# A change to a kernel

A Trainium2 kernel in raw Bass. Each change is traced through the code before it is run; then its result is given, and at the end why.

## The inputs

The reference program's inputs, by name, type and shape:

~~~text
x: float32 [3125, 256]
src: int32 [53125]
dst: int32 [53125]
L0_gnn_w: float32 [1]
L0_gnn_W1: float32 [64, 256]
L0_gnn_W2: float32 [32, 64]
L0_gnn_W3: float32 [256, 32]
L0_mix_Wq: float32 [256, 256]
L0_mix_Wkv: float32 [512, 256]
L0_mix_Wproj: float32 [256, 256]
L0_mix_bproj: float32 [256]
L0_ffn_router_w: float32 [8, 256]
L0_ffn_w1: float32 [8, 256, 256]
L0_ffn_b1: float32 [8, 256]
L0_ffn_w2: float32 [8, 256, 256]
L0_ffn_b2: float32 [8, 256]
~~~

## The kernel

This version passes the check below. Parts that the changes do not touch are left out, as marked.

~~~python
from contextlib import ExitStack
import concourse.bass as bass
import concourse.mybir as mybir
from concourse.alu_op_type import AluOpType as ALU
F32, F16, BF16 = mybir.dt.float32, mybir.dt.float16, mybir.dt.bfloat16
F32R = mybir.dt.float32r
I32, U32 = mybir.dt.int32, mybir.dt.uint32
ACT = mybir.ActivationFunctionType
AX_X = mybir.AxisListType.X
N, D = 3125, 256
NE = 53125
TP = 125
NT = N // TP
J = 5
G = NT // J
EC = NE // TP
P = 128
H1, H2 = 64, 32
NX = 8
HD = 32
NH = D // HD
EPS = 1e-5
MAGIC = 12582912.0
# ... lines 24 to 30 stand in the diff
GT = TP // W
CODE = 16384
KW = 126
BLOCKS = [(0, 4), (4, 8), (8, 12), (12, 16), (16, 20), (20, 24), (24, 25)]
NBLK = len(BLOCKS)
HALF_TILES = 12
MC = 31
ROUT = [(0, 2), (2, 7), (7, 12), (12, 17), (17, 22), (22, 25)]
NR = len(ROUT)
BEHIND = 3
# ... lines 41 to 51 stand in the diff
    codes = nc.dram_tensor("codes", (NE, 1), F32, kind="Internal").ap()
    xs = nc.dram_tensor("xs", (RR + (P - TP) * NT, ROW), F32, kind="Internal").ap()
    xs_next = nc.dram_tensor("xs_next", (RR, WIDE), F32, kind="Internal").ap()
    with ExitStack() as ctx:
        def sb(name, shape, dt=F32):
            return ctx.enter_context(nc.sbuf_tensor(name, shape, dt))
        def sem(name):
            return ctx.enter_context(nc.semaphore(name))
        bank = [ctx.enter_context(nc.psum_tensor(f"bank{i}", [P, 512], F32)) for i in range(8)]
        agg = bank[0:3]
        lg_ps = bank[3]
        m0, m1, h0, h1 = bank[4:8]
        y0, y1, spare = bank[0:3]
        spread_ps, mix_ps = h0, h1
        ctx_ps = (lg_ps[:, CTX0:CTX0 + D + 1], spare[:, 0:D + 1])
        setup_ps = m1
        den_ps = h0[0:TP, CB:CB + NH]
        by_token = [y0[0:TP, 0:D], y1[0:TP, 0:D], spare[0:TP, 0:D], y0[0:TP, D:2 * D], y1[0:TP, D:2 * D]]
        pos_ps = h1
        xt_ps, hid_ps, y_ps = (y0, y1), (m0, m1), (h0, h1)
        class Region:
            def __init__(self, name, words):
                self.t, self.at, self.words = sb(name, [P, words]), 0, words
            def restart(self, at=0):
                self.at = at
                return self
            def take(self, rows, n, dt=F32):
                words = n if dt in (F32, I32) else (n + 1) // 2
                v = self.t[0:rows, self.at:self.at + words]
                self.at += words
                assert self.at <= self.words
                return v if dt == F32 else v.bitcast(dt)[:, 0:n]
        rows = sb("rows", [P, NT, ROW])
        xb = rows[0:TP, :, 0:D]
# ... lines 86 to 105 left out
        assert r.at <= adjT_at + NT * P
# ... lines 107 to 109 left out
        assert r.at <= adjT_at - 2
# ... lines 111 to 114 left out
        x2 = r.take(TP, 3 * J * D).rearrange("p (s j d) -> p s j d", s=3, j=J)
# ... lines 116 to 118 left out
        to_row = r.take(P, NCH, I32)
        past = r.take(1, 2 * MC * NX).rearrange("p (r c x) -> p r c x", r=2, c=MC)
        passed_by = r.take(1, MC * NX).rearrange("p (c x) -> p c x", c=MC)
# ... lines 122 to 127 stand in the diff
        spill_t = r.take(TP, NT + 1, BF16)[:, 0:NT]
        spill_dst = r.take(TP, 1, I32)
        spill_rhs = r.take(TP, N + 1, BF16)[:, 0:N]
# ... lines 131 to 167 left out
        ones = sb("ones", [TP, P])
# ... lines 169 to 171 left out
        iota_x = sb("iota_x", [TP, J, NX])
# ... lines 173 to 175 left out
        epsc = sb("epsc", [TP, 1])
        warm = sb("warm", [TP, 1])
        ones16 = sb("ones16", [P, P], BF16)
        before = sb("before", [TP, TP], BF16)
        token_of = sb("token_of", [TP, NT])
        base = sb("base", [TP, 2 * NX])
        null = sb("null", [P, WIDE])
# ... lines 183 to 189 left out
        list_row = sb("list_row", [1, 2, NX + 1])
# ... lines 191 to 210 left out
        ksum = sb("ksum", [P, 2])
        ksum_of = sb("ksum_of", [P, 2, NH])
        den = sb("den", [TP, 2, 2 * NH])
# ... lines 214 to 236 stand in the diff
        ends = sb("ends", [1, 2, NX])
        expert_i = sb("expert_i", [1, 2 * MC], I32)
        row_of = sb("row_of", [1, 2 * MC], I32)
        need_of = sb("need_of", [1, MC], I32)
        edges_in, z_in, gnn_in, q_in, kv_in, mix_in, ffn_in = map(sem, (
            "edges_in", "z_in", "gnn_in", "q_in", "kv_in", "mix_in", "ffn_in"))
        x_in = [sem(f"x_in{g}") for g in range(G)]
        pool_set, pool_step, iotas_set, eps_set, dve_step, act_step = map(sem, (
            "pool_set", "pool_step", "iotas_set", "eps_set", "dve_step", "act_step"))
        stats_done, std_done, shift_done, xn_done, xn_added, bp_added = map(sem, (
            "stats_done", "std_done", "shift_done", "xn_done", "xn_added", "bp_added"))
        t1_ready, t1_copied, zk_ready, z_copied, q_read, q_ready, k_read = map(sem, (
            "t1_ready", "t1_copied", "zk_ready", "z_copied", "q_read", "q_ready", "k_read"))
        k_done, qp_done, ctx_used, ctx_ready, ctx_copied, ksum_done, ctx_turned, ctx_back = map(sem, (
            "k_done", "qp_done", "ctx_used", "ctx_ready", "ctx_copied", "ksum_done", "ctx_turned", "ctx_back"))
        heads_ready, heads_masked, mout_ready, mout_done = map(sem, (
            "heads_ready", "heads_masked", "mout_ready", "mout_done"))
        zstep, zparts_done, ztab_stored = map(sem, ("zstep", "zparts_done", "ztab_stored"))
        codes_done, codes_stored, diag_done, first_ready, row_done, rows_landed, start_done = map(sem, (
            "codes_done", "codes_stored", "diag_done", "first_ready", "row_done", "rows_landed", "start_done"))
        wins_landed = [sem(f"wins_landed{b}") for b in range(NB)]
        rows_in = [sem(f"rows_in{b}") for b in range(NB)]
        value_done, held_done, held_ready, turned, keys_done, spill_known = map(sem, (
            "value_done", "held_done", "held_ready", "turned", "keys_done", "spill_known"))
        pad_zeroed, wident_done, koh_done, loh_done, chunk_ready, adj_done = map(sem, (
            "pad_zeroed", "wident_done", "koh_done", "loh_done", "chunk_ready", "adj_done"))
        turned_in = [sem(f"turned_in{s}") for s in range(2)]
        summed, agg_ready = map(sem, ("summed", "agg_ready"))
        den_ready, den_inv, widened, den_spread, qn_done, mix_ready, mix_added = map(sem, (
            "den_ready", "den_inv", "widened", "den_spread", "qn_done", "mix_ready", "mix_added"))
        spill_copied, spill_landed, spill_step, spill_ready, spill_summed = map(sem, (
            "spill_copied", "spill_landed", "spill_step", "spill_ready", "spill_summed"))
        h1_done, h1_dve, g2_ready, h2_act, h2_dve = map(sem, ("h1_done", "h1_dve", "g2_ready", "h2_act", "h2_dve"))
        w_in, b2_in, b2_step, b2_done, rows_set, null_set, nulls_stored = map(sem, (
            "w_in", "b2_in", "b2_step", "b2_done", "rows_set", "null_set", "nulls_stored"))
        g3_ready, x2_done, stats2_done, var2_done, std2_done, shift2_done, tk_done = map(sem, (
            "g3_ready", "x2_done", "stats2_done", "var2_done", "std2_done", "shift2_done", "tk_done"))
        t3_ready, tkT_done, lg_ready, lg_read, diff_done, ex_done, oh_done, pos_ready, pos_read = map(sem, (
# ... lines 275 to 280 stand in the diff
        xt_ready, xT_done, w_copied, hid_ready, gelu_done, y_ready, ys_done = map(sem, (
            "xt_ready", "xT_done", "w_copied", "hid_ready", "gelu_done", "y_ready", "ys_done"))
        passed, restored, below_done = sem("passed"), sem("restored"), sem("below_done")
# ... lines 284 to 288 left out
        def quad_of(tile):
            g = [lo <= tile < hi for lo, hi in ROUT].index(True)
            j = tile - ROUT[g][0]
            return slice(j % 3 * H2, (j % 3 + 1) * H2), max(2 * g - 1, 0) + j // 3
        def copies_to(g):
            return sum(3 if hi - lo == J else 2 for lo, hi in ROUT[:g])
        def h2_at(lo, hi, step=1):
            return h2T.rearrange("p (s n) -> p s n", n=TP)[:, lo:hi:step, :]
        def ps_at(ps, lo, hi, step=1):
            return ps[:, 0:4 * TP].rearrange("p (s n) -> p s n", n=TP)[:, lo:hi:step, :]
# ... lines 299 to 307 left out
        def _(sp):
            def load_x(g):
                tiles = a["x"].rearrange("(g t p) d -> g p t d", p=TP, g=G)[g]
                sp.dma_start(xb[0:112, g * J:(g + 1) * J, :], tiles[0:112]).then_inc(x_in[g], 16)
                sp.dma_start(xb[112:TP, g * J:(g + 1) * J, :], tiles[112:TP]).then_inc(x_in[g], 16)
            for g in range(3):
                load_x(g)
            sp.dma_start(src, a["src"].rearrange("(p c) -> p c", p=TP)).then_inc(edges_in, 16)
            sp.dma_start(dst[:], a["dst"].rearrange("(p c) -> p c", p=TP)).then_inc(edges_in, 16)
            for g in range(3, G):
                load_x(g)
            sp.dma_start(wself[:], a["w"].rearrange("(a b) -> a b", a=1).to_broadcast([TP, 1])).then_inc(gnn_in, 16)
            sp.dma_start(w2g[0:H1, :], a["W2T"]).then_inc(gnn_in, 16)
            sp.dma_start(w2g[H1:2 * H1, :], a["W2T"]).then_inc(gnn_in, 16)
            for q in range(3):
                sp.dma_start(w3g[q * H2:(q + 1) * H2, :], a["W3T"]).then_inc(gnn_in, 16)
            sp.dma_start(b2own[:], a["b2"].rearrange("e (q f) -> (e q) f", f=NX * D // P)).then_inc(b2_in, 16)
            sp.dma_start(bp[:], a["bp"].rearrange("(a d) -> a d", a=1).to_broadcast([TP, D])).then_inc(mix_in, 16)
            sp.dma_start(wp[:], a["WpT"].rearrange("(k p) h -> p k h", p=P)).then_inc(mix_in, 16)
            sp.wait_ge(codes_done, 1)
            sp.dma_start(codes.rearrange("(p c) a -> p (c a)", p=TP), code).then_inc(codes_stored, 16)
            sp.dma_start(rw[:], a["rT"].rearrange("(k p) h -> p k h", p=P)).then_inc(ffn_in, 16)
            sp.wait_ge(null_set, 1)
            sp.dma_start(rows[TP:P, :, :], null[0:P - TP, 0:ROW].rearrange("p (a d) -> p a d", a=1).to_broadcast(
                [P - TP, NT, ROW])).then_inc(spare_rows, 16)
            for to, w in ((xs, ROW), (xs_next, WIDE)):
                sp.dma_start(to[NX * CAP:RR, :].rearrange("(b p) d -> p b d", p=P),
                             null[:, 0:w].rearrange("p (a d) -> p a d", a=1).to_broadcast([P, NULLS, w])
                             ).then_inc(nulls_stored, 16)
            sp.wait_ge(keys_done, 2)
            sp.wait_ge(codes_stored, 16)
            for k in range(2):
                for at, name in ((k * D, "w1"), ((2 + k) * D, "w2")):
                    sp.dma_start(w_all[:, :, at:at + D], a[name].rearrange("e (k p) f -> k p e f", p=P)[k]
                                 ).then_inc(w_in, 16)
            sp.dma_start(w_all[:, :, 4 * D:WROW], a["b1T"].rearrange("p (e k) -> p e k", e=NX)).then_inc(w_in, 16)
            sp.wait_ge(b2_step, 5)
            sp.wait_ge(rows_set, 3)
            for s in range(3):
                sp.dma_start(b2all[s:s + 1, :, :].rearrange("a e d -> a (e d)"), b2part[:, s, :]).then_inc(b2_done, 16)
            sp.wait_ge(xn_done, NT)
            sp.wait_ge(ctx_used, NT)
            for t in range(NT):
                sp.wait_ge(adj_done, NBLK * (t + 1))
                if t >= 2:
                    sp.wait_ge(summed, t - 1)
                sp.dma_start_transpose(adjT[:, t % 2, :, :], adj[:, t % 2, :, :]).then_inc(turned_in[t % 2], 16)
# ... lines 355 to 361 stand in the diff
                    sp.wait_ge(added[c % XB], c // XB * 16)
                if c < MC:
                    sp.dma_start(xch[:, c % XB, 0:ROW], xs[bass.ds(at, P), :]).then_inc(xch_in[c % XB], 16)
                else:
                    sp.wait_ge(landed, sp.value_load(need_of[0:1, c - MC:c - MC + 1], min_val=1, max_val=MC))
                    sp.dma_start(xch[:, c % XB, :], xs_next[bass.ds(at, P), :]).then_inc(xch_in[c % XB], 16)
            sp.wait_ge(table_done, 1)
            sp.wait_ge(nulls_stored, (2 + 2 * NX) * 16)
            sp.wait_ge(sent, NT * 16)
            for c in range(NCH):
                load_chunk(c)
            for s in range(XB):
                sp.wait_ge(added[s], len(range(s, NCH, XB)) * 16)
        @block.gpsimd
        def _(pool):
            nc.gpsimd.memset(epsc[:], EPS).then_inc(eps_set, 1)
# ... lines 378 to 384 left out
            nc.gpsimd.memset(before[:], 1.0).then_inc(rows_set, 1)
            nc.gpsimd.memset(null[:, 0:D], 0.0)
            nc.gpsimd.memset(null[:, ROW:WIDE], 0.0)
            nc.gpsimd.memset(null[:, D:ROW], NOWHERE).then_inc(null_set, 1)
            nc.gpsimd.memset(b2all[:], 0.0).then_inc(rows_set, 1)
            nc.gpsimd.memset(rows[0:TP, :, D:ROW], 0.0).then_inc(rows_set, 1)
            pool.wait_ge(pool_step, 2)
            nc.gpsimd.affine_select(out=ident[:], in_=ident[:], compare_op=ALU.not_equal, fill=1.0, base=0,
                                    pattern=[[-1, P]], channel_multiplier=1).then_inc(pool_set, 1)
# ... lines 394 to 397 left out
            nc.gpsimd.iota(iota16[:], [[1, P]], base=0, channel_multiplier=0,
                           allow_small_or_imprecise_dtypes=True)
            nc.gpsimd.iota(iota_x[:], [[0, J], [1, NX]], base=0, channel_multiplier=0,
                           allow_small_or_imprecise_dtypes=True).then_inc(iotas_set, 1)
            blocks = same_head[:].rearrange("p (b c) -> p b c", c=HD)
            nc.gpsimd.affine_select(out=blocks, in_=blocks, compare_op=ALU.is_ge, fill=0.0, base=0,
                                    pattern=[[-HD, P // HD], [0, HD]], channel_multiplier=1).then_inc(pool_step, 1)
            pool.wait_ge(pool_step, 3)
            nc.gpsimd.affine_select(out=blocks, in_=blocks, compare_op=ALU.is_ge, fill=0.0, base=HD - 1,
                                    pattern=[[HD, P // HD], [0, HD]], channel_multiplier=-1)
# ... lines 408 to 410 left out
            def set_tables():
                pool.wait_ge(rows_set, 3)
                nc.gpsimd.affine_select(out=before[:], in_=before[:], compare_op=ALU.is_gt, fill=0.0, base=0,
                                        pattern=[[1, TP]], channel_multiplier=-1)
# ... lines 415 to 421 stand in the diff
                nc.gpsimd.iota(chunk_of[:], [[1, MC]], base=0, channel_multiplier=0,
                               allow_small_or_imprecise_dtypes=True)
                nc.gpsimd.iota(list_row[:, :, NX], [[0, 2]], base=NX * CAP + NULLS * P - MC * P, channel_multiplier=0,
                               allow_small_or_imprecise_dtypes=True)
                nc.gpsimd.iota(chunk_row[:], [[P, MC]], base=0, channel_multiplier=0,
                               allow_small_or_imprecise_dtypes=True).then_inc(rows_set, 1)
                pool.wait_ge(rows_set, 4)
                nc.gpsimd.tensor_copy(rows[0:TP, :, D], token_of[:]).then_inc(rows_set, 1)
            def keep(t):
                pool.wait_ge(xn_done, t + 1)
                nc.gpsimd.tensor_scalar(xb[:, t, :], xb[:, t, :], rstd1[:, t:t + 1], shift[:, t:t + 1], ALU.mult,
                                        ALU.add).then_inc(xn_added, 1)
            def split_z(g):
# ... lines 435 to 438 left out
                nc.gpsimd.tensor_tensor(zr[:], z[:, here, :], zparts[:, here, 0, :], ALU.subtract).then_inc(zstep, 1)
# ... lines 440 to 442 left out
                nc.gpsimd.tensor_tensor(zparts[:, here, 2, :], zr[:], zparts[:, here, 1, :],
                                        ALU.subtract).then_inc(zparts_done, 1)
# ... lines 445 to 474 left out
            for t in range(NT):
# ... lines 476 to 479 left out
                nc.gpsimd.tensor_copy(wide[:, t % 2, :].rearrange("p (h a) -> p h a", a=HD),
                                      heads.to_broadcast([TP, NH, HD])).then_inc(widened, 1)
# ... lines 482 to 484 left out
                nc.gpsimd.tensor_tensor(xb[:, t, :], xb[:, t, :], bp[:], ALU.add).then_inc(bp_added, 1)
# ... lines 486 to 505 left out
            def send(t):
                nc.gpsimd.indirect_dma_start(xs, bass.IndirectOffsetOnAxis(slot_i[:, t, 0:1], 0),
                                             rows[:, t, :], None).then_inc(sent, 16)
# ... lines 509 to 514 stand in the diff
            def hand_on(c):
                pool.wait_ge(ys_done, c + 1)
                nc.gpsimd.indirect_dma_start(xs_next, bass.IndirectOffsetOnAxis(to_row[:, c:c + 1], 0),
                                             xch[:, c % XB, :], None, bounds_check=RR - 1, oob_is_err=False
                                             ).then_inc(added[c % XB], 16)
            def write_rows(c):
                pool.wait_ge(ys_done, c + 1)
                nc.gpsimd.indirect_dma_start(out, bass.IndirectOffsetOnAxis(to_row[:, c:c + 1], 0),
                                             xch[:, c % XB, PART:WIDE], None, bounds_check=N - 1, oob_is_err=False
# ... lines 524 to 536 left out
        def _(act):
# ... lines 538 to 543 left out
            nc.scalar.activation(std[:, 0:J], mv[:, 0:J, 1], ACT.Sqrt, bias=epsc[:]).then_inc(std_done, 1)
# ... lines 545 to 550 left out
            def read_projections(t):
                s = t % 2
                act.wait_ge(zk_ready, t + 1)
                nc.scalar.copy(z[:, t, :], (y0, y1)[s][0:TP, 0:H1]).then_inc(z_copied, 1)
# ... lines 555 to 557 left out
                nc.scalar.activation(rk[:, s, :], (y0, y1)[s][0:TP, H1:H1 + D], ACT.Relu).then_inc(k_read, 1)
# ... lines 559 to 563 left out
            def store_chunks(n):
# ... lines 565 to 572 left out
                to = adj[:, t % 2, :, 0:TP].rearrange("p t (c u) -> p c t u", u=W)[:, lo:hi, :, :]
# ... lines 574 to 576 left out
            for t in range(NT):
                if t in (1, 8):
                    lo, hi = (J, 3 * J) if t == 1 else (3 * J, NT)
                    act.wait_ge(stats_done, 2 if t == 1 else 3)
                    nc.scalar.activation(std[:, lo:hi], mv[:, lo:hi, 1], ACT.Sqrt, bias=epsc[:]).then_inc(std_done, 1)
# ... lines 582 to 596 left out
            nc.scalar.activation(h2_at(0, 3)[0:64], ps_at(m0, 0, 3)[0:64], ACT.Relu)
            nc.scalar.activation(h2_at(1, 2)[64:96], ps_at(m0, 1, 2)[64:96], ACT.Relu).then_inc(h2_act, 1)
            act.wait_ge(g2_ready, 3)
# ... lines 600 to 609 stand in the diff
                for j in range(hi - lo):
                    nc.scalar.activation(xb[:, lo + j, :], x2[:, g % 3, j, :], ACT.Identity,
                                         scale=rstd2[:, g % 2, j:j + 1], bias=shift2[:, g % 2, j:j + 1]).then_inc(tk_done, 1)
            def copy_tokens(g):
                n = ROUT[g][1] - ROUT[g][0]
# ... lines 615 to 618 left out
                for k, ps in enumerate((m0, m1)):
                    nc.scalar.copy(tkT[:, g % 2, k, 0:wide], ps[:, 0:wide]).then_inc(tkT_done, 1)
                if n == J:
                    nc.scalar.copy(tkT[:, g % 2, :, 4 * TP:5 * TP], h0[:, 0:CB].rearrange("p (k n) -> p k n", k=2)
                                   ).then_inc(tkT_done, 1)
# ... lines 624 to 627 left out
            for g in range(NR):
# ... lines 629 to 631 left out
                act.wait_ge(diff_done, g + 1)
# ... lines 633 to 651 left out
            def restore(c):
                s = c % XB
                nc.scalar.activation(xch[:, s, PART:WIDE], xch[:, s, 0:D], ACT.Identity,
                                     scale=xch[:, s, SPAN:SPAN + 1], bias=xch[:, s, MEAN:MEAN + 1]).then_inc(restored, 1)
# ... lines 656 to 665 left out
        def _(dve):
# ... lines 667 to 680 left out
            def shifts(t0, t1, n):
# ... lines 682 to 684 left out
                nc.vector.scalar_tensor_tensor(shift[:, t0:t1], mv[:, t0:t1, 0], -1.0, rstd[:, t0:t1], ALU.mult,
                                               ALU.mult).then_inc(shift_done, 1)
                dve.wait_ge(shift_done, n)
            def normalize(t):
                if t >= 4:
                    dve.wait_ge(ctx_used, t - 3)
                nc.vector.tensor_scalar(xn[:, t % 4, 0:D], xb[:, t, :], rstd[:, t:t + 1], shift[:, t:t + 1],
                                        ALU.mult, ALU.add).then_inc(xn_done, 1)
# ... lines 693 to 712 left out
            def finish_codes():
# ... lines 714 to 716 left out
                nc.vector.tensor_scalar(diag, ident[0:TP, 0:TP], gid[:, 0:1], None, ALU.mult).then_inc(diag_done, 1)
            def find_rows():
# ... lines 719 to 721 left out
                first = setup_ps[0:TP, 0:TP].rearrange("p (a n) -> p a n", a=1).to_broadcast([TP, NB, TP])
# ... lines 723 to 738 left out
            def read_windows(second):
                if not second:
                    for b in range(NB):
                        dve.wait_ge(wins_landed[b], 16)
                    nc.vector.tensor_tensor(
                        value, win, group_code[:].rearrange("p (b a) -> p b a", a=1).to_broadcast([TP, NB, P]),
                        ALU.subtract).then_inc(value_done, 1)
                else:
                    dve.wait_ge(value_done, 1)
                    flat = "p b n -> p (b n)"
# ... lines 749 to 753 left out
            def make_keys(second):
# ... lines 755 to 762 left out
                got = setup_ps[:, 0:n]
# ... lines 764 to 872 left out
            def divide(t):
# ... lines 874 to 876 left out
                nc.vector.tensor_tensor(qn[:, t % 2, :], spread_ps[:, 0:CB], qp_all[:, t, :],
                                        ALU.mult).then_inc(qn_done, 1)
# ... lines 879 to 892 left out
            with dve.If(dve.value_load(spill[0:1, 0:1], min_val=0, max_val=1) > 0):
                dve.wait_ge(summed, NT)
                with dve.Fori(0, EC) as c:
# ... lines 896 to 901 left out
                    nc.vector.tensor_tensor(
                        spill_rhs.rearrange("p (t l) -> p t l", t=NT),
                        spill_l.rearrange("p (a l) -> p a l", a=1).to_broadcast([TP, NT, TP]),
                        spill_t.rearrange("p (t a) -> p t a", a=1).to_broadcast([TP, NT, TP]), ALU.mult
                    ).then_inc(spill_ready, 1)
                dve.wait_ge(spill_summed, EC)
            def relu(to, got):
                return nc.vector.tensor_scalar(to, got, 0.0, None, ALU.max)
            dve.wait_ge(agg_ready, 1)
            relu(h1T[:, 2 * 4 * TP:3 * 4 * TP], agg[2][:, 0:4 * TP])
            relu(h1T[0:H1, 3 * 4 * TP:3 * 4 * TP + TP], lg_ps[0:H1, 0:TP]).then_inc(h1_dve, 1)
# ... lines 913 to 919 left out
            def chain(ins):
                link(ins)
            def add_graph(g):
                lo, hi = ROUT[g]
# ... lines 924 to 940 stand in the diff
                n = hi - lo
# ... lines 942 to 954 stand in the diff
                dve.wait_ge(lg_read, g + 1)
                for j in range(n):
# ... lines 957 to 974 stand in the diff
                return per_token[:, 0:n].rearrange("p (n a) -> p n a", a=1).to_broadcast([TP, n, 2])
            def weigh(g):
                lo, hi = ROUT[g]
                n = hi - lo
                dve.wait_ge(ex_done, g + 1)
                nc.vector.tensor_tensor(first[:, 0:n, :], first[:, 0:n, :], of_both(ex, n), ALU.max)
                chain(nc.vector.tensor_scalar(exs[:, 0:n], ex[:, 0:n], 1.0, None, ALU.add))
# ... lines 982 to 1004 stand in the diff
            for g in range(NR):
                if g + 1 < NR:
                    scale(g + 1)
                choose(g)
                if g + 2 < NR:
                    add_graph(g + 2)
                weigh(g)
# ... lines 1012 to 1020 stand in the diff
                last = nc.vector.tensor_tensor(upto[:, r2, :, :], up_to[:], nch[:, r2:r2 + 1, :].to_broadcast([1, NX, NX]),
                                               ALU.mult)
            chain(last)
            chain(nc.vector.tensor_reduce(ends[:], upto[:], AX_X, ALU.add))
            for r2 in range(2):
                last = nc.vector.tensor_tensor(past[:, r2, :, :], ends[:, r2:r2 + 1, :].to_broadcast([1, MC, NX]),
                                               chunk_of[:].rearrange("p (c a) -> p c a", a=1).to_broadcast([1, MC, NX]),
                                               ALU.is_le)
            chain(last)
            nc.vector.tensor_tensor(passed_by, past[:, 1, :, :], ends[:, 0:1, :].to_broadcast([1, MC, NX]), ALU.mult)
            chain(nc.vector.tensor_reduce(expert_f[:], past[:], AX_X, ALU.add))
            chain(nc.vector.tensor_reduce(need[:], passed_by, AX_X, ALU.max))
            nc.vector.tensor_scalar(need_of[:], need[:], 1.0, None, ALU.max)
            chain(nc.vector.scalar_tensor_tensor(list_row[:, :, 0:NX], ends[:], -float(P), list_row[:, :, 0:NX],
                                                 ALU.mult, ALU.add))
            chain(nc.vector.tensor_tensor(to_next[:], list_row[:, :, 1:NX + 1], list_row[:, :, 0:NX], ALU.subtract))
            for r2 in range(2):
# ... lines 1038 to 1058 left out
            def weigh_rows(c):
# ... lines 1060 to 1065 left out
                nc.vector.scalar_tensor_tensor(xch[:, s, PART:WIDE], y_ps[c % 2][:, 0:D], xch[:, s, weight:weight + 1],
                                               xch[:, s, PART:WIDE], ALU.mult, ALU.add).then_inc(ys_done, 1)
# ... lines 1068 to 1075 left out
        def _(pe):
# ... lines 1077 to 1080 left out
            def keep_clock(ps, n):
                for _ in range(n):
                    nc.tensor.matmul(ps[:], ones16[:], zeros[:], start=True, stop=True)
# ... lines 1084 to 1171 left out
            def add_up(t, i):
# ... lines 1173 to 1183 left out
                if i == 3:
                    first, end = rows_of(t)
                    to = agg[(t % HALF_TILES) // 4][first:end, (t % 4) * TP:(t % 4 + 1) * TP] if t < NT - 1 else \
# ... lines 1187 to 1267 left out
            zero(lg_ps[:, 0:TP], False).then_inc(agg_ready, 1)
# ... lines 1269 to 1271 left out
            def graph2(ps, tiles, first):
                for t in tiles:
                    half, end = rows_of(t)
                    q, at = quad_of(t)
                    to = 2 if t == NT - 1 else at - first
# ... lines 1277 to 1286 left out
            def graph3(g):
                lo, hi = ROUT[g]
                pe.wait_ge(h2_act, 1 if g < 3 else 2)
                if g >= 2:
                    pe.wait_ge(h2_dve, 1 if g < NR - 1 else 2)
                if g >= 1:
                    pe.wait_ge(x2_done, lo)
                for t in range(lo, hi):
                    q, at = quad_of(t)
                    nc.tensor.matmul(by_token[t - lo], h2T[q, at * TP:(at + 1) * TP], w3g[q, :],
                                     start=True, stop=True).then_inc(g3_ready, 1)
            def transpose_tokens(g):
# ... lines 1299 to 1302 left out
                else:
                    pe.wait_ge(tkT_done, copies_to(g))
                pe.wait_ge(tk_done, hi)
                for j in range(hi - lo):
                    for k in range(2):
                        ps = (m0, m1)[k][:, j * TP:(j + 1) * TP] if j < 4 else h0[:, k * TP:(k + 1) * TP]
                        last = nc.tensor.transpose(ps, xb[:, lo + j, k * P:(k + 1) * P], ident[0:TP, 0:TP])
                last.then_inc(t3_ready, 1)
            def logits(g):
                pe.wait_ge(tkT_done, copies_to(g + 1))
# ... lines 1313 to 1316 left out
                for j in range(ROUT[g][1] - ROUT[g][0]):
                    for k in range(2):
                        last = nc.tensor.matmul(lg_ps[0:TP, j * NX:(j + 1) * NX], tkT[:, g % 2, k, j * TP:(j + 1) * TP],
# ... lines 1320 to 1339 stand in the diff
            graph3(1)
            keep_clock(lg_ps, 7)
            transpose_tokens(0)
            keep_clock(lg_ps, 4)
            logits(0)
            for g in range(NR):
                if g + 2 < NR:
                    graph3(g + 2)
                if g + 1 < NR:
                    pe.wait_ge(tkT_done, copies_to(g + 1))
                    keep_clock(m0, 8)
                    transpose_tokens(g + 1)
                positions(g)
                if g + 1 < NR:
                    pe.wait_ge(lg_read, g + 1)
                    keep_clock(lg_ps, 3)
# ... lines 1356 to 1364 stand in the diff
                if c >= 2:
                    pe.wait_ge(xT_done, c - 1)
                for k in range(2):
# ... lines 1368 to 1381 left out
            def second_layer(c):
                pe.wait_ge(gelu_done, c + 1)
                if c >= 2:
                    pe.wait_ge(ys_done, c - 1)
                nc.tensor.matmul(y_ps[c % 2][:, 0:D], ones16[:], b2c[:, c % 3, :], start=True, stop=False)
                for f in range(2):
# ... lines 1388 to 1398 stand in the diff
            for c in range(NCH):
                if c + 2 < NCH:
                    turn_rows(c + 2)
# ... lines 1402 to 1425 left out
~~~

## The check

Each version is built for the chip and then run in the instruction-level simulator with its race detector on. The run must end, and the outputs must be finite and agree with the reference within bounds. A version can fail by a data race, a semaphore race, a deadlock, NaN or inf, wrong values, a read of memory that it has not written, or a refusal by the build. The simulator fills memory that was never written with NaN and refuses most reads of bytes that still belong to an earlier tile. The race detector takes semaphore waits and drains, with what follows from them, as order. Queue order serves between TensorE's matmuls and transposes, except in the row-tile case below; on another engine it does not order a compute instruction's write after an earlier compute instruction's read, whatever the distance. It also counts as data races, when nothing orders them, two engines on one PSUM bank and 32-partition quadrant, reads included; two matmuls from different row tiles of one tiling mode into one bank and quadrant; and two Pool instructions in which different Q7 cores both read or both write the same 16 partitions, the cores being counted from each operand's start partition. A wait on an engine's compute instruction covers its earlier compute instructions. Most reads of SBUF or PSUM bytes last written under another tensor's name are refused, padding included.

## Change 1, to the kernel above

~~~diff
--- before.py
+++ after.py
@@ -24,7 +24,7 @@
 CB = 2 * TP
 ROW = D + 6
 PART, WIDE = ROW, ROW + D
-TOKEN, NEXT, W_LOW, W_HIGH, SPAN, MEAN = range(D, D + 6)
+TOKEN, NEXT, W_LOW, W_HIGH, MEAN, SPAN = range(D, D + 6)
 W = 5
 NG = N // W
 NB = NG // TP
@@ -41,11 +41,13 @@
 EARLY_COUNTS = {21: (0,), 22: (1, 2), 23: (3, 4), 24: (5, 6)}
 XB = 8
 NCH = 2 * MC
-CAP = P + N + 3
+CAP = 27 * TP
+FRONT = 2 * TP
 NULLS = MC - -(-N // P)
 RR = NX * CAP + NULLS * P
 NOWHERE = 65536.0
 CTX0 = 128
+assert CAP >= FRONT + N and FRONT >= P and CAP % TP == 0
 assert NG == NB * TP and GT * W == TP and NE % TP == 0
 def build(nc, a, out):
     ztab = nc.dram_tensor("ztab", (N, 3 * H1), BF16, kind="Internal").ap()
@@ -122,6 +124,7 @@
         expert_f, prior, first_row = (r.take(1, 2 * MC).rearrange("p (r c) -> p r c", r=2) for _ in range(3))
         need = r.take(1, MC)
         upto = r.take(1, 2 * NX * NX).rearrange("p (r x y) -> p r x y", r=2, x=NX)
+        oh = r.take(TP, NT * 2 * NX, BF16).rearrange("p (t r x) -> p t r x", t=NT, r=2)
         r.restart()
         spill_rows = r.take(TP, 3 * H1, BF16).rearrange("p (s h) -> p s h", s=3)
         spill_l = r.take(TP, TP, BF16)
@@ -214,23 +217,19 @@
         wide = sb("wide", [TP, 2, D])
         qn = sb("qn", [P, 2, 2 * TP])
         stats2 = sb("stats2", [TP, 2, J, 6])
-        mv2 = sb("mv2", [TP, 2, J, 2])
         std2 = sb("std2", [TP, 2, J])
         rstd2 = sb("rstd2", [TP, 2, J])
         shift2 = sb("shift2", [TP, 2, J])
         lg = sb("lg", [TP, J, NX])
         top = sb("top", [TP, J, NX])
         top_at = sb("top_at", [TP, J, NX], U32)
-        top_atf = sb("top_atf", [TP, J, 2])
         role = sb("role", [TP, J, 2])
         first = sb("first", [TP, J, 2])
         ex = sb("ex", [TP, J])
         exs = sb("exs", [TP, J])
-        oh = sb("oh", [TP, J, 2, NX], BF16)
-        ohs = sb("ohs", [TP, 2, NX])
         cum = sb("cum", [TP, 2 * NX], BF16)
         place = sb("place", [TP, J, 2 * NX])
-        slot_f = sb("slot_f", [TP, J, 2])
+        slot_f = sb("slot_f", [TP, J])
         slot_i = sb("slot_i", [P, NT, 1], I32)
         held_of = sb("held_of", [1, 2, NX])
         nch = sb("nch", [1, 2, NX])
@@ -275,6 +274,7 @@
             "t3_ready", "tkT_done", "lg_ready", "lg_read", "diff_done", "ex_done", "oh_done", "pos_ready", "pos_read"))
         slot_done, cum_done, cnt_ready, table_done = map(sem, (
             "slot_done", "cum_done", "cnt_ready", "table_done"))
+        span_done, top_done, slot_known = sem("span_done"), sem("top_done"), sem("slot_known")
         sent, landed, spare_rows = sem("sent"), sem("landed"), sem("spare_rows")
         xch_in = [sem(f"xch_in{s}") for s in range(XB)]
         added = [sem(f"added{s}") for s in range(XB)]
@@ -355,7 +355,7 @@
                 if 2 <= t < 2 + 2 * NX:
                     r2, e = divmod(t - 2, NX)
                     to, w = ((xs, ROW), (xs_next, WIDE))[r2]
-                    sp.dma_start(to[e * CAP:e * CAP + P, :], null[:, 0:w]).then_inc(nulls_stored, 16)
+                    sp.dma_start(to[e * CAP + FRONT - P:e * CAP + FRONT, :], null[:, 0:w]).then_inc(nulls_stored, 16)
             def load_chunk(c):
                 at = sp.value_load(row_of[0:1, c:c + 1], min_val=0, max_val=RR - P)
                 if c >= XB:
@@ -415,7 +415,7 @@
                 nc.gpsimd.iota(token_of[:], [[TP, NT]], base=0, channel_multiplier=1,
                                allow_small_or_imprecise_dtypes=True).then_inc(rows_set, 1)
                 nc.gpsimd.iota(slot_i[:, :, 0], [[P - TP, NT]], base=RR - TP, channel_multiplier=1)
-                nc.gpsimd.iota(base[:], [[0, 2], [CAP, NX]], base=P, channel_multiplier=0,
+                nc.gpsimd.iota(base[:], [[0, 2], [CAP, NX]], base=FRONT, channel_multiplier=0,
                                allow_small_or_imprecise_dtypes=True)
                 nc.gpsimd.iota(e_diff[:], [[1, NX], [-1, NX]], base=0, channel_multiplier=0,
                                allow_small_or_imprecise_dtypes=True)
@@ -509,6 +509,7 @@
             pool.wait_ge(spare_rows, 16)
             for g, (lo, hi) in enumerate(ROUT):
                 pool.wait_ge(tk_done, hi)
+                pool.wait_ge(span_done, g + 1)
                 pool.wait_ge(slot_done, g + 1)
                 for t in range(lo, hi):
                     send(t)
@@ -600,10 +601,15 @@
             nc.scalar.activation(h2_at(5, 9)[0:64], ps_at(h0, 0, 4)[0:64], ACT.Relu)
             nc.scalar.activation(h2_at(5, 9, 2)[64:96], ps_at(h0, 0, 4, 2)[64:96], ACT.Relu).then_inc(h2_act, 1)
             def token_scale(g):
-                n = ROUT[g][1] - ROUT[g][0]
+                lo, hi = ROUT[g]
                 act.wait_ge(var2_done, g + 1)
-                nc.scalar.activation(std2[:, g % 2, 0:n], mv2[:, g % 2, 0:n, 1], ACT.Sqrt, bias=epsc[:]
+                if g >= 2:
+                    act.wait_ge(shift2_done, g - 1)
+                nc.scalar.activation(std2[:, g % 2, 0:hi - lo], rows[0:TP, lo:hi, SPAN], ACT.Sqrt, bias=epsc[:]
                                      ).then_inc(std2_done, 1)
+                act.wait_ge(std2_done, g + 1)
+                nc.scalar.activation(rows[0:TP, lo:hi, SPAN], std2[:, g % 2, 0:hi - lo], ACT.Identity,
+                                     bias=ones[:, 0:1]).then_inc(span_done, 1)
             def normalize_tokens(g):
                 lo, hi = ROUT[g]
                 act.wait_ge(shift2_done, g + 1)
@@ -924,17 +930,18 @@
                 if g >= 3:
                     dve.wait_ge(tk_done, ROUT[g - 3][1])
                 dve.wait_ge(g3_ready, hi)
+                for j in range(min(3, hi - lo)):
+                    both = hi - lo > j + 3
+                    end = j + 4 if both else j + 1
+                    got = (y0, y1, spare)[j][0:TP, 0:(1 + both) * D].rearrange("p (j d) -> p j d", d=D)
+                    nc.vector.scalar_tensor_tensor(x2[:, g % 3, j:end:3, :], got, 0.0, xb[:, lo + j:lo + end:3, :],
+                                                   ALU.max, ALU.add).then_inc(x2_done, 1 + both)
+                dve.wait_ge(x2_done, hi)
                 for t in range(lo, hi):
-                    nc.vector.scalar_tensor_tensor(x2[:, g % 3, t - lo, :], by_token[t - lo], 0.0, xb[:, t, :],
-                                                   ALU.max, ALU.add).then_inc(x2_done, 1)
-                for t in range(lo, hi):
-                    dve.wait_ge(x2_done, t + 1)
                     nc.vector.bn_stats(stats2[:, g % 2, t - lo, :], x2[:, g % 3, t - lo, :]).then_inc(stats2_done, 1)
                 dve.wait_ge(stats2_done, hi)
-                if g >= 2:
-                    dve.wait_ge(std2_done, g - 1)
                 for j in range(hi - lo):
-                    last = nc.vector.bn_aggr(mv2[:, g % 2, j, :], stats2[:, g % 2, j, :])
+                    last = nc.vector.bn_aggr(rows[0:TP, lo + j, MEAN:SPAN + 1], stats2[:, g % 2, j, :])
                 last.then_inc(var2_done, 1)
             def scale(g):
                 lo, hi = ROUT[g]
@@ -942,13 +949,12 @@
                 dve.wait_ge(std2_done, g + 1)
                 if g >= 2:
                     dve.wait_ge(tk_done, ROUT[g - 2][1])
-                nc.vector.tensor_scalar(rows[0:TP, lo:hi, SPAN], std2[:, g % 2, 0:n], 1.0, None, ALU.add)
-                nc.vector.tensor_copy(rows[0:TP, lo:hi, MEAN], mv2[:, g % 2, 0:n, 0])
                 chain(nc.vector.reciprocal(rstd2[:, g % 2, 0:n], std2[:, g % 2, 0:n]))
-                nc.vector.scalar_tensor_tensor(shift2[:, g % 2, 0:n], mv2[:, g % 2, 0:n, 0], -1.0, rstd2[:, g % 2, 0:n],
+                nc.vector.scalar_tensor_tensor(shift2[:, g % 2, 0:n], rows[0:TP, lo:hi, MEAN], -1.0, rstd2[:, g % 2, 0:n],
                                                ALU.mult, ALU.mult).then_inc(shift2_done, 1)
             def choose(g):
-                n = ROUT[g][1] - ROUT[g][0]
+                lo, hi = ROUT[g]
+                n = hi - lo
                 dve.wait_ge(lg_ready, g + 1)
                 nc.vector.tensor_copy(lg[:, 0:n, :].rearrange("p j x -> p (j x)"), lg_ps[0:TP, 0:n * NX]
                                       ).then_inc(lg_read, 1)
@@ -957,18 +963,16 @@
                     last = nc.vector.max(top[:, j, :], lg[:, j, :])
                 chain(last)
                 for j in range(n):
-                    nc.vector.max_index(top_at[:, j, :], top[:, j, :], lg[:, j, :])
+                    last = nc.vector.max_index(top_at[:, j, :], top[:, j, :], lg[:, j, :])
+                last.then_inc(top_done, 1)
                 nc.vector.tensor_tensor(ex[:, 0:n], top[:, 0:n, 1], top[:, 0:n, 0], ALU.subtract).then_inc(diff_done, 1)
-                dve.wait_ge(diff_done, g + 1)
-                chain(nc.vector.tensor_copy(top_atf[:, 0:n, :], top_at[:, 0:n, 0:2]))
+                dve.wait_ge(top_done, g + 1)
                 for r2, (order, pick) in enumerate(((ALU.is_lt, ALU.min), (ALU.is_gt, ALU.max))):
-                    nc.vector.tensor_tensor(first[:, 0:n, r2], top_atf[:, 0:n, 0], top_atf[:, 0:n, 1], order)
-                    last = nc.vector.tensor_tensor(role[:, 0:n, r2], top_atf[:, 0:n, 0], top_atf[:, 0:n, 1], pick)
+                    nc.vector.tensor_tensor(first[:, 0:n, r2], top_at[:, 0:n, 0], top_at[:, 0:n, 1], order)
+                    last = nc.vector.tensor_tensor(role[:, 0:n, r2], top_at[:, 0:n, 0], top_at[:, 0:n, 1], pick)
                 chain(last)
-                if g >= 1:
-                    dve.wait_ge(pos_ready, g)
                 for r2 in range(2):
-                    last = nc.vector.tensor_tensor(oh[:, 0:n, r2, :], iota_x[:, 0:n, :],
+                    last = nc.vector.tensor_tensor(oh[:, lo:hi, r2, :], iota_x[:, 0:n, :],
                                                    role[:, 0:n, r2:r2 + 1].to_broadcast([TP, n, NX]), ALU.is_equal)
                 last.then_inc(oh_done, 1)
             def of_both(per_token, n):
@@ -982,23 +986,15 @@
                 chain(nc.vector.reciprocal(exs[:, 0:n], exs[:, 0:n]))
                 nc.vector.tensor_tensor(rows[0:TP, lo:hi, W_LOW:W_HIGH + 1], first[:, 0:n, :], of_both(exs, n), ALU.mult)
                 dve.wait_ge(pos_ready, g + 1)
-                flat = base[:].rearrange("p (a n) -> p a n", a=1).to_broadcast([TP, n, 2 * NX])
                 nc.vector.tensor_tensor(place[:, 0:n, :], pos_ps[0:TP, 0:n * 2 * NX].rearrange("p (j n) -> p j n", j=n),
-                                        flat, ALU.add).then_inc(pos_read, 1)
+                                        oh[:, lo:hi].rearrange("p j r x -> p j (r x)"), ALU.mult).then_inc(pos_read, 1)
                 dve.wait_ge(pos_read, g + 1)
-                chain(nc.vector.tensor_tensor(place[:, 0:n, :], place[:, 0:n, :],
-                                              oh[:, 0:n].rearrange("p j r x -> p j (r x)"), ALU.mult))
-                chain(nc.vector.tensor_reduce(slot_f[:, 0:n, :], place[:, 0:n, :].rearrange("p j (r x) -> p j r x", r=2),
-                                              AX_X, ALU.add))
-                nc.vector.tensor_copy(rows[0:TP, lo:hi, NEXT], slot_f[:, 0:n, 1])
-                nc.vector.tensor_copy(slot_i[0:TP, lo:hi, :], slot_f[:, 0:n, 0:1]).then_inc(slot_done, 1)
-                if g + 1 < NR:
-                    chain(nc.vector.tensor_reduce(ohs[:], oh[:, 0:n].rearrange("p j r x -> p r x j"), AX_X, ALU.add))
-                    nc.vector.tensor_tensor(cum[:], cum[:], ohs[:].rearrange("p r x -> p (r x)"), ALU.add
-                                            ).then_inc(cum_done, 1)
-            nc.vector.memset(cum[:], 0.0).then_inc(cum_done, 1)
-            dve.wait_ge(cum_done, 1)
+                nc.vector.tensor_reduce(slot_f[:, 0:n], place[:, 0:n, 0:NX], AX_X, ALU.add).then_inc(slot_known, 1)
+                nc.vector.tensor_reduce(rows[0:TP, lo:hi, NEXT], place[:, 0:n, NX:2 * NX], AX_X, ALU.add)
+                dve.wait_ge(slot_known, g + 1)
+                nc.vector.tensor_copy(slot_i[0:TP, lo:hi, 0], slot_f[:, 0:n]).then_inc(slot_done, 1)
             dve.wait_ge(rows_set, 6)
+            nc.vector.tensor_scalar(cum[:], base[:], 1.0 / TP, None, ALU.mult).then_inc(cum_done, 1)
             add_graph(0)
             scale(0)
             add_graph(1)
@@ -1012,9 +1008,9 @@
             nc.vector.tensor_scalar(up_to[:], e_diff[:], 0.0, None, ALU.is_ge)
             dve.wait_ge(cnt_ready, 1)
             counts = lg_ps[0:1, 0:2 * NX].rearrange("p (r x) -> p r x", r=2)
-            chain(nc.vector.tensor_copy(held_of[:], counts))
-            nc.vector.tensor_tensor(list_row[:, :, 0:NX], held_of[:], base[0:1, :].rearrange("p (r x) -> p r x", r=2),
-                                    ALU.add)
+            nc.vector.tensor_copy(list_row[:, :, 0:NX], counts)
+            chain(nc.vector.tensor_tensor(held_of[:], counts, base[0:1, :].rearrange("p (r x) -> p r x", r=2),
+                                          ALU.subtract))
             chain(nc.vector.tensor_scalar(nch[:], held_of[:], 1.0 / P, (P - 1.0) / P - 0.5 + 0.25 / P, ALU.mult, ALU.add))
             chain(nc.vector.tensor_scalar(nch[:], nch[:], MAGIC, -MAGIC, ALU.add, ALU.add))
             for r2 in range(2):
@@ -1320,20 +1316,25 @@
                                                 rw[:, k, :], start=(k == 0), stop=(k == 1))
                 last.then_inc(lg_ready, 1)
             def positions(g):
-                rows_n = ROUT[g][1] - ROUT[g][0]
-                pe.wait_ge(oh_done, g + 1)
-                pe.wait_ge(cum_done, g + 1)
+                lo, hi = ROUT[g]
+                rows_n = hi - lo
+                n = 2 * NX
+                placed = pos_ps[0:TP, 0:rows_n * n]
                 if g >= 1:
                     pe.wait_ge(pos_read, g)
-                n = 2 * NX
-                nc.tensor.matmul(pos_ps[0:TP, 0:rows_n * n], before[:], oh[:, 0:rows_n].rearrange("p j r x -> p (j r x)"),
+                else:
+                    pe.wait_ge(cum_done, 1)
+                nc.tensor.matmul(placed.rearrange("p (j n) -> p j n", n=n), ones16[0:TP, 0:TP],
+                                 cum[:].rearrange("p (a n) -> p a n", a=1).to_broadcast([TP, rows_n, n]),
                                  start=True, stop=False)
-                for j in range(rows_n - 1):
-                    later = oh[:, j, :, :].rearrange("p (a r) x -> p a (r x)", a=1).to_broadcast([TP, rows_n - 1 - j, n])
-                    nc.tensor.matmul(pos_ps[0:TP, (j + 1) * n:rows_n * n].rearrange("p (j n) -> p j n", n=n),
+                for t in range(hi - 1):
+                    if t == lo:
+                        pe.wait_ge(oh_done, g + 1)
+                    j = max(t + 1 - lo, 0)
+                    later = oh[:, t, :, :].rearrange("p (a r) x -> p a (r x)", a=1).to_broadcast([TP, rows_n - j, n])
+                    nc.tensor.matmul(placed[:, j * n:].rearrange("p (j n) -> p j n", n=n),
                                      ones16[0:TP, 0:TP], later, start=False, stop=False)
-                nc.tensor.matmul(pos_ps[0:TP, 0:rows_n * n].rearrange("p (j n) -> p j n", n=n), ones16[0:TP, 0:TP],
-                                 cum[:].rearrange("p (a n) -> p a n", a=1).to_broadcast([TP, rows_n, n]),
+                nc.tensor.matmul(placed, before[:], oh[:, lo:hi].rearrange("p j r x -> p (j r x)"),
                                  start=False, stop=True).then_inc(pos_ready, 1)
             graph3(0)
             keep_clock(lg_ps, 7)
@@ -1356,9 +1357,9 @@
                     logits(g + 1)
             pe.wait_ge(lg_read, NR)
             nc.tensor.matmul(lg_ps[0:1, 0:2 * NX], ones16[0:TP, 0:1], cum[:], start=True, stop=False)
-            for j in range(ROUT[-1][1] - ROUT[-1][0]):
-                last = nc.tensor.matmul(lg_ps[0:1, 0:2 * NX], ones16[0:TP, 0:1], oh[:, j, :, :].rearrange("p r x -> p (r x)"),
-                                        start=False, stop=(j == ROUT[-1][1] - ROUT[-1][0] - 1))
+            for t in range(NT):
+                last = nc.tensor.matmul(lg_ps[0:1, 0:2 * NX], ones16[0:TP, 0:1], oh[:, t, :, :].rearrange("p r x -> p (r x)"),
+                                        start=False, stop=(t == NT - 1))
             last.then_inc(cnt_ready, 1)
             def turn_rows(c):
                 pe.wait_ge(xch_in[c % XB], (c // XB + 1) * 16)
@@ -1388,11 +1389,12 @@
                     last = nc.tensor.matmul(y_ps[c % 2][:, 0:D], hT[:, c % 2, f * P:(f + 1) * P],
                                             wc[:, c % 3, (2 + f) * D:(3 + f) * D], start=False, stop=(f == 1))
                 last.then_inc(y_ready, 1)
+            pe.wait_ge(tkT_done, copies_to(NR))
+            keep_clock(m0, 22)
             pe.wait_ge(pos_read, NR)
             pe.wait_ge(x2_done, NT)
-            pe.wait_ge(tkT_done, copies_to(NR))
             pe.wait_ge(table_done, 1)
-            keep_clock(m0, 20)
+            keep_clock(m0, 8)
             turn_rows(0)
             turn_rows(1)
             first_layer(0)
~~~

### Trace

1. Hunks in order.
- MEAN and SPAN swap: MEAN = 260, SPAN = 261 of ROW = 262.
- CAP = 3375, FRONT = 250; NULLS = 6, RR = 27768.
- `oh` becomes [125, 25, 2, 8] bf16 inside region `r`.
- `mv2`, `top_atf`, `ohs` go; `slot_f` is [TP, J].
- New semaphores: span_done, top_done, slot_known.
- Null stores move to `FRONT - P`; the `base` iota starts at FRONT.
- `send` also waits for span_done.
- `token_scale` reads and rewrites column SPAN.
- `add_graph` pairs tokens per bank and aggregates into `rows`.
- `scale`, `choose` and `weigh` are reworked; `cum` becomes a constant.
- The table counts, `positions`, the count matmuls and the clock matmuls on m0 change.

2. Geometry. The asserts: 3375 >= 250 + 3125 holds with equality, 250 >= 128, and 3375 % 125 = 0. List e fills at most rows e*3375+250 to (e+1)*3375, so it stops at the next expert's block. Chunks reach at most 127 rows below the base; the nulls cover `e * CAP + FRONT - P` up to the base, 128 rows. For unused chunks, `list_row[:, :, NX]` gives 27000 + 768 - 3968 + 128c; c = 25 gives 27000, the first null row. Every row a chunk can touch is written.

3. Is `cum` exact in bf16? base/125 = 2 + 27e, at most 191, below 256, so rounding to bf16 gives the integer even though 1/125 is inexact. Ones over 125 rows return 250 + 3375e in PSUM. `base` is ready because DVE waits `rows_set, 6`: three memsets, token_of, chunk_row and the copy make six.

4. `positions`. Sizes are 2, 5, 5, 5, 5, 3.
- g = 0: the cum matmul starts, t = 0 waits oh_done 1, j = 1, one tile gets it; then `before` stops.
- g = 1 (lo 2, hi 7): t = 0, 1 give j = 0 and all five tiles; t = 2..5 give j = 1..4 with 4..1 tiles.
- g = 5 (22, 25): t = 0..21 go to all three tiles, t = 22, 23 to 2 and 1.

The wait at `t == lo` always executes since hi - 1 > lo, and older tiles were covered by earlier waits. Output and moving shapes agree. The sum is base plus earlier tiles plus earlier rows.

5. The first `positions(0)` matmul now writes h1 before oh_done. Could an old reader of h1 be live? Of `h2_dve`, `graph3(2)` itself waits only for 1. The printed ACT relus around there read m0 and h0. A DVE relu of h1 would stand in the omitted DVE lines before the cum write, and `pe.wait_ge(cum_done, 1)` covers every earlier DVE instruction. Later groups wait `pos_read, g`.

6. Paired adds. n = 5: j = 0 takes y0 columns 0:512 into x2 slots 0 and 3; j = 1 takes y1 into 1 and 4; j = 2 takes spare alone. This matches `by_token`. n = 2 and n = 3 have no pair. Increments are 2 + 2 + 1 = 5, so x2_done still ends at hi. The input is one bank of PSUM plus SBUF. An increment of 2 on a compute instruction is unusual: the Trainium skill says compute semaphores go up by 1, though for DMA it fixes 16. No printed line shows the builder refusing 2; this remains a small residue.

7. Statistics. `bn_aggr` writes mean and variance to columns 260 and 261. Pool's memset of those columns precedes `rows_set, 6`. ACT waits var2_done, takes the Sqrt, waits its own std2_done, then overwrites SPAN with std + 1. DVE reads MEAN after std2_done, which follows var2_done; SPAN is another column. `ones` is written in omitted lines.

8. Is std2 overwritten too soon? Sqrt(g) reuses the slot of g - 2. DVE's reciprocal is closed by `shift2_done, g - 1`. ACT's Identity(g-2) also read it, and queue order does not cover that. Chain: var2_done g+1 follows g3_ready of group g; PE issues `graph3(g)` after `transpose_tokens(g - 2)`, which waits tk_done, and tk_done follows Identity(g-2) on ACT. Ordered. The added shift2_done wait cannot block: `scale(g - 2)` precedes `add_graph(g)` on DVE.

9. stats2 on reuse: bn_aggr(g-2) leads to std2_done, which `scale(g - 2)` waited for before add_graph(g). The dropped std2_done wait guarded mv2, which no longer exists; `rows` columns are per tile.

10. `choose`. max_index raises top_done, and DVE waits it before reading top_at. Comparing U32 inputs into fp32 is exact for 0..7. Dropping the diff_done wait leaves `ex` and `top`: `weigh(g)` waits ex_done, which ACT raises after diff_done, before choose(g+1) rewrites either. `oh` is per tile, so the removed pos_ready wait guarded a reuse that is gone.

11. `weigh`. `place` = PSUM times oh; oh's writes are covered through oh_done, PE and pos_ready. The first reduce raises slot_known; the NEXT reduce follows without its own increment. Would weigh(g+1) overwrite `place` while NEXT still reads? choose(g+1) waits lg_read on a later DVE instruction and chains others, which covers that reduce. The slot copy waits slot_known, so slot_f has landed. slot_done sits on an instruction after the NEXT reduce and the W_LOW write, so `send` sees all DVE columns; span_done covers SPAN, tk_done covers xb.

12. Table. lg_ps holds base + counts: `cum` once plus all 25 tiles. list_row takes that; held_of subtracts base, so nch counts only held rows. The chain on held_of covers the list_row copy. One PSUM operand each.

13. m0 clocks: `tkT_done, copies_to(NR)` means ACT has finished reading m0; nothing printed reads it again before first_layer. DVE reads banks 3 and 7 meanwhile, so no bank clash.

14. `oh` in the region: 200 words after `upto`, before the restart. The spill overlay takes 96 + 63 + 13 + 1 + 1563 = 1736 words from 0, inside x2's 3840 words plus what precedes. The region size and its older tenants are in omitted lines, so the sum cannot be formed. Choose(0) follows lg_ready, far behind the graph phase.

15. Weighing: no fault follows from printed lines. The riskiest access is Sqrt(g) over std2, closed by the transpose/graph3 chain of step 8; next is h1 in positions(0), closed by cum_done. Residues are the increment of 2 and the region space. The forecast is a pass.

Verdict before the run: it passes the check (chance of passing: 79 in 100).

### Result

The version passed the check.

## Why change 1 passed

A near version failed with a data race:

~~~text
PsumBankConflict: PSUM bank conflict (core 0): PE WRITE(bank0) and the earlier PE WRITE(bank0) both use PSUM bank 0, partitions 0-31, and nothing orders them: the earlier instruction is PE instruction #1632 and engine PE is only synchronized with PE instructions through #1613. PSUM collision: two Tensor Engine matmuls from different row tiles (stationary operands at SBUF partitions 0 and 32, tiling mode 32x128) write the same PSUM bank quadrant (partitions 0-124 and 0-124) without ordering. The PE array runs different row tiles of one tiling mode concurrently; on trn2 this is NRT error 1004 (PSUM_COLLISION) at 4 or more fp32 columns per matmul and silently wrong sums at 1-2 columns.
[cut]
~~~

From that version to this one:

~~~diff
--- before.py
+++ after.py
@@ -69,5 +69,5 @@
         setup_ps = m1
         den_ps = h0[0:TP, CB:CB + NH]
-        by_token = [ps[0:TP, h * D:(h + 1) * D] for ps in (y0, y1, spare) for h in range(2)]
+        by_token = [y0[0:TP, 0:D], y1[0:TP, 0:D], spare[0:TP, 0:D], y0[0:TP, D:2 * D], y1[0:TP, D:2 * D]]
         pos_ps = h1
         xt_ps, hid_ps, y_ps = (y0, y1), (m0, m1), (h0, h1)
@@ -930,12 +930,13 @@
                 if g >= 3:
                     dve.wait_ge(tk_done, ROUT[g - 3][1])
-                for t in range(lo, hi, 2):
-                    end = min(t + 2, hi)
-                    dve.wait_ge(g3_ready, end)
-                    got = (y0, y1, spare)[(t - lo) // 2][0:TP, 0:(end - t) * D].rearrange("p (j d) -> p j d", d=D)
-                    nc.vector.scalar_tensor_tensor(x2[:, g % 3, t - lo:end - lo, :], got, 0.0, xb[:, t:end, :],
-                                                   ALU.max, ALU.add).then_inc(x2_done, end - t)
+                dve.wait_ge(g3_ready, hi)
+                for j in range(min(3, hi - lo)):
+                    both = hi - lo > j + 3
+                    end = j + 4 if both else j + 1
+                    got = (y0, y1, spare)[j][0:TP, 0:(1 + both) * D].rearrange("p (j d) -> p j d", d=D)
+                    nc.vector.scalar_tensor_tensor(x2[:, g % 3, j:end:3, :], got, 0.0, xb[:, lo + j:lo + end:3, :],
+                                                   ALU.max, ALU.add).then_inc(x2_done, 1 + both)
+                dve.wait_ge(x2_done, hi)
                 for t in range(lo, hi):
-                    dve.wait_ge(x2_done, t + 1)
                     nc.vector.bn_stats(stats2[:, g % 2, t - lo, :], x2[:, g % 3, t - lo, :]).then_inc(stats2_done, 1)
                 dve.wait_ge(stats2_done, hi)
~~~

The delicate place is the paired add. One instruction now reads two tokens from one bank, which invites putting neighbouring tokens there. `quad_of` takes the stationary rows from `j % 3 * H2`, so tokens j and j+1 of a group come from different row tiles. `by_token` puts j = 0 and 3 in y0, 1 and 4 in y1, and 2 in spare. Each bank is therefore written from one row tile only, and TensorE queue order is enough. The add follows that layout with `j:end:3`, and `dve.wait_ge(g3_ready, hi)` keeps DVE off a bank whose second half is still being written.

The near version filled banks with neighbours, `for ps in (y0, y1, spare) for h in range(2)`. Tokens 0 and 1 then met in y0, which is bank0, from partitions 0 and 32. These are the bank, the two stationary starts and the 32x128 mode of the message. The message does not name the source lines, but in the printed code only `graph3` writes through `by_token`, and `by_token` is the only line of the repair that moves a TensorE write.

The rule stands in the message and in the Trainium skill's page on PSUM: different row tiles may not write one bank and quadrant at the same time. The good `by_token` line also stands in the kernel before the change and protected it there.

On a chip. No chip run of this version is shown, and a pass in the simulator leaves that open.

The trace in hindsight. The forecast was right. Step 6 came nearest to the deciding place: it recounted the pairs (slots 0 and 3, 1 and 4, 2 alone) and noted that they match `by_token`. It did not ask which row tile writes each bank, nor name `g3_ready, hi` as the guard between PE and DVE, so the real risk was left untested.

Step 15 called std2 the riskiest access; its chain holds. Step 5 rested on left-out DVE lines, and step 14 on a left-out region size and earlier tenants. The result settles both for the check. It also settles that the build takes the increment of 2, which step 6 left open.

To carry over. When matmul outputs are regrouped so that one read takes several from a PSUM bank, list for each bank and quadrant the row tiles (stationary start partitions) that write it: TensorE queue order does not cover different row tiles of one tiling mode. Check also that the reader waits for the last write into that bank.
